# A change to a kernel

A Trainium2 kernel in Tile. Each change is traced through the code before it is run; then its result is given, and at the end why.

## The reference

~~~python
import numpy as np
import jax
import jax.numpy as jnp
def _softmax(x, axis=-1):
    return jax.nn.softmax(x, axis=axis)
def _gelu(x):
    return jax.nn.gelu(x, approximate=True)
def _silu(x):
    return jax.nn.silu(x)
def _sigmoid(x):
    return jax.nn.sigmoid(x)
def _layernorm(x, axis=-1, eps=1e-05):
    m = jnp.mean(x, axis=axis, keepdims=True)
    v = jnp.var(x, axis=axis, keepdims=True)
    return (x - m) / jnp.sqrt(v + eps)
def _scatter_add(tgt, idx, src, axis=0):
    return tgt.at[idx].add(src)
def _segment_sum(src, seg, n):
    return jax.ops.segment_sum(src, seg, n)
kernel_name = 'mk_prb_d1_jaxref_r2_d10c29'
def setup_inputs(seed: int=0):
    np.random.seed(seed)
    _w = jnp.asarray
    def _L0_attn_setup():
        import jax, jax.numpy as jnp
        import numpy as np
        B, S, D, H = (4, 1024, 512, 16)
        HD = D // H
        key = jax.random.key(seed)
        ks = jax.random.split(key, 5)
        s = 1.0 / np.sqrt(D)
        return {'x': jax.random.normal(ks[0], (B, S, D), dtype=jnp.float32), 'W_attn': jax.random.normal(ks[1], (D, 3 * D), dtype=jnp.float32) * s, 'b_attn': jnp.zeros((3 * D,), dtype=jnp.float32), 'W_proj': jax.random.normal(ks[2], (D, D), dtype=jnp.float32) * s, 'b_proj': jnp.zeros((D,), dtype=jnp.float32)}
    _L0_attn_in = _L0_attn_setup()
    def _L0_ffn_setup():
        import jax, jax.numpy as jnp
        import numpy as np
        BLOCK = 16
        _GRID = jnp.array([0.0, 0.5, 1.0, 1.5, 2.0, 3.0, 4.0, 6.0], dtype=jnp.float32)
        _MID = jnp.array([0.25, 0.75, 1.25, 1.75, 2.5, 3.5, 5.0], dtype=jnp.float32)
        def fp4_quant_dequant(x):
            shape = x.shape
            xb = x.reshape(shape[:-1] + (shape[-1] // BLOCK, BLOCK))
            scale = jnp.max(jnp.abs(xb), axis=-1, keepdims=True) / 6.0
            scale = jnp.maximum(scale, jnp.float32(1e-12))
            xn = xb / scale
            idx = jnp.searchsorted(_MID, jnp.abs(xn))
            q = _GRID[idx] * jnp.sign(xn) * scale
            return q.reshape(shape)
        def fp4_linear(x, w):
            xq = fp4_quant_dequant(x)
            wq = fp4_quant_dequant(w)
            return jnp.einsum('bsk,nk->bsn', xq, wq)
        key = jax.random.key(seed)
        k1, k2, k3, k4 = jax.random.split(key, 4)
        H, I = (512, 1408)
        x = jax.random.normal(k1, (4, 2048, H), dtype=jnp.float32)
        w_gate = jax.random.normal(k2, (I, H), dtype=jnp.float32) * 0.02
        w_up = jax.random.normal(k3, (I, H), dtype=jnp.float32) * 0.02
        w_down = jax.random.normal(k4, (H, I), dtype=jnp.float32) * 0.02
        return {'x': x, 'w_gate': w_gate, 'w_up': w_up, 'w_down': w_down}
    _L0_ffn_in = _L0_ffn_setup()
    _d = {'L0_attn_x': _L0_attn_in['x'], 'L0_attn_W_attn': _L0_attn_in['W_attn'], 'L0_attn_b_attn': _L0_attn_in['b_attn'], 'L0_attn_W_proj': _L0_attn_in['W_proj'], 'L0_attn_b_proj': _L0_attn_in['b_proj'], 'L0_ffn_w_gate': _L0_ffn_in['w_gate'], 'L0_ffn_w_up': _L0_ffn_in['w_up'], 'L0_ffn_w_down': _L0_ffn_in['w_down']}
    _x0 = _d['L0_attn_x']
    _d['L0_attn_x'] = jax.random.normal(jax.random.fold_in(jax.random.key(seed), 1), (8, 1024, 512), dtype=_x0.dtype)
    del _x0
    return _d
def reference(L0_attn_x, L0_attn_W_attn, L0_attn_b_attn, L0_attn_W_proj, L0_attn_b_proj, L0_ffn_w_gate, L0_ffn_w_up, L0_ffn_w_down):
    def _L0_attn_ref(x, W_attn, b_attn, W_proj, b_proj):
        import jax, jax.numpy as jnp
        import numpy as np
        B, S, D, H = (4, 1024, 512, 16)
        HD = D // H
        Bx, Sx, Dx = x.shape
        qkv = x @ W_attn + b_attn
        q, k, v = jnp.split(qkv, 3, axis=-1)
        q = q.reshape(Bx, Sx, H, HD).transpose(0, 2, 1, 3)
        k = k.reshape(Bx, Sx, H, HD).transpose(0, 2, 1, 3)
        v = v.reshape(Bx, Sx, H, HD).transpose(0, 2, 1, 3)
        att = jnp.einsum('bhqd,bhkd->bhqk', q, k) * HD ** (-0.5)
        causal = jnp.tril(jnp.ones((Sx, Sx), dtype=bool))
        att = jnp.where(causal[None, None], att, -jnp.inf)
        att = jax.nn.softmax(att, axis=-1)
        y = jnp.einsum('bhqk,bhkd->bhqd', att, v)
        y = y.transpose(0, 2, 1, 3).reshape(Bx, Sx, Dx)
        return y @ W_proj + b_proj
    def _L0_ffn_ref(x, w_gate, w_up, w_down):
        import jax, jax.numpy as jnp
        import numpy as np
        BLOCK = 16
        _GRID = jnp.array([0.0, 0.5, 1.0, 1.5, 2.0, 3.0, 4.0, 6.0], dtype=jnp.float32)
        _MID = jnp.array([0.25, 0.75, 1.25, 1.75, 2.5, 3.5, 5.0], dtype=jnp.float32)
        def fp4_quant_dequant(x):
            shape = x.shape
            xb = x.reshape(shape[:-1] + (shape[-1] // BLOCK, BLOCK))
            scale = jnp.max(jnp.abs(xb), axis=-1, keepdims=True) / 6.0
            scale = jnp.maximum(scale, jnp.float32(1e-12))
            xn = xb / scale
            idx = jnp.searchsorted(_MID, jnp.abs(xn))
            q = _GRID[idx] * jnp.sign(xn) * scale
            return q.reshape(shape)
        def fp4_linear(x, w):
            xq = fp4_quant_dequant(x)
            wq = fp4_quant_dequant(w)
            return jnp.einsum('bsk,nk->bsn', xq, wq)
        gate = fp4_linear(x, w_gate)
        y = fp4_linear(x, w_up)
        h = jax.nn.silu(gate) * y
        return fp4_linear(h, w_down)
    x = L0_attn_x
    xn = _layernorm(x, axis=-1)
    x = x + _L0_attn_ref(xn, L0_attn_W_attn, L0_attn_b_attn, L0_attn_W_proj, L0_attn_b_proj) + _L0_ffn_ref(xn, L0_ffn_w_gate, L0_ffn_w_up, L0_ffn_w_down)
    return x
_drawn_inputs = setup_inputs
def setup_inputs(seed=0):
    import zlib
    import numpy as np
    out = dict(_drawn_inputs(seed))
    spreads = {'L0_attn_b_attn': (0.0, 0.1), 'L0_attn_b_proj': (0.0, 0.1)}
    factors = {}
    for name, (base, spread) in spreads.items():
        noise = np.random.default_rng([zlib.crc32(name.encode()), seed]).standard_normal(out[name].shape)
        drawn = base * np.exp(spread * noise) if base else spread * noise
        out[name] = jnp.asarray(drawn.astype(out[name].dtype))
    for name, factor in factors.items():
        out[name] = (out[name] * factor).astype(out[name].dtype)
    return out
~~~

## The kernel

This version passes the check below.

~~~python
import itertools
from contextlib import ExitStack
import concourse.bass as bass
import concourse.tile as tile
from concourse import mybir
from concourse.masks import make_causal_mask, make_identity
from concourse._compat import with_exitstack
F32 = mybir.dt.float32
F32R = mybir.dt.float32r
BF16 = mybir.dt.bfloat16
I32 = mybir.dt.int32
AF = mybir.ActivationFunctionType
ALU = mybir.AluOpType
AX = mybir.AxisListType
PSUM = bass.MemoryType.PSUM
DRAM = bass.MemoryType.DRAM
P = 128
HEADS = 16
BLOCK = 16
EPS = 1e-5
MASKED = -1e30
@with_exitstack
def kernel_body(
    ctx: ExitStack,
    tc: tile.TileContext,
    x: bass.AP,
    w_attn: bass.AP,
    b_attn: bass.AP,
    w_proj: bass.AP,
    b_proj: bass.AP,
    w_gate: bass.AP,
    w_up: bass.AP,
    w_down: bass.AP,
    out: bass.AP,
):
    nc = tc.nc
    B, S, D = x.shape
    I = w_gate.shape[0]
    HD = D // HEADS
    NC = D // P
    NI = I // P
    NT = S // P
    QT = 2
    QW = QT * P
    HPC = P // HD
    HU = 2
    NU = HEADS // HU
    assert NU == NT
    QG = 4
    W = QG * P
    VW = HD + 1
    AHEAD = 10
    LAG = 5
    SCALE = HD**-0.5
    CW = 4 * P
    chunks = [(c, min(CW, I - c)) for c in range(0, I, CW)]
    const = ctx.enter_context(tc.tile_pool(name="const", bufs=1))
    p1 = ctx.enter_context(tc.tile_pool(name="p1", bufs=1))
    p2 = ctx.enter_context(tc.tile_pool(name="p2", bufs=2))
    p3 = ctx.enter_context(tc.tile_pool(name="p3", bufs=3))
    p4 = ctx.enter_context(tc.tile_pool(name="p4", bufs=4))
    p5 = ctx.enter_context(tc.tile_pool(name="p5", bufs=5))
    p8 = ctx.enter_context(tc.tile_pool(name="p8", bufs=8))
    dram = ctx.enter_context(tc.tile_pool(name="dram", bufs=3, space=DRAM))
    ps_g = ctx.enter_context(tc.tile_pool(name="ps_g", bufs=6, space=PSUM))
    ps_a = ctx.enter_context(tc.tile_pool(name="ps_a", bufs=1, space=PSUM))
    ident = const.tile([P, P], F32, name="ident")
    make_identity(nc, ident)
    mask = const.tile([P, P], F32, name="mask")
    make_causal_mask(nc, mask, mask_val=MASKED)
    power = const.tile([P, 1], F32, name="power")
    nc.gpsimd.memset(power, -0.5)
    pick_f = p1.tile([P, HPC, P], F32, name="full")
    pick = const.tile([P, HPC, P], F32R, name="pick")
    nc.gpsimd.memset(pick_f, 0.0)
    for k in range(HPC):
        nc.gpsimd.memset(pick_f[k * HD : (k + 1) * HD, k, :], 1.0)
    nc.vector.tensor_copy(pick, pick_f)
    shifts = []
    for k in range(2):
        sh = const.tile([P, QG, P], F32, name=f"shift{k}")
        nc.gpsimd.memset(sh, 0.0)
        shifts.append(sh)
    v_out = const.tile([P, QT, HEADS // 2, VW], F32, name="v")
    nc.gpsimd.memset(v_out, 1.0)
    bqk = const.tile([P, 2, NC], F32, name="bqk")
    bv = const.tile([P, NC], F32, name="bv")
    bp = const.tile([P, D], F32, name="bp")
    wgT = const.tile([P, NC, I], F32, name="wgT")
    wuT = const.tile([P, NC, I], F32, name="wuT")
    wdT = const.tile([P, NI, D], F32, name="wdT")
    wa_in = w_attn.rearrange("(c p) f -> p c f", p=P)
    wp_in = w_proj.rearrange("(c p) f -> p c f", p=P)
    clock = [0.0]
    waiting_list = []
    class Later:
        def __init__(self, us, action):
            self.due, self.action = clock[0] + us, action
            waiting_list.append(self)
        def now(self):
            if self.action is not None:
                action, self.action = self.action, None
                action()
    def passed(us):
        clock[0] += us
        for entry in [e for e in waiting_list if e.due <= clock[0]]:
            waiting_list.remove(entry)
            entry.now()
    class Ring:
        def __init__(self, pool, name, src):
            self.pool, self.name, self.src = pool, name, src
            self.cols = itertools.cycle(range(0, src.shape[2], 2 * P))
            self.loaded = []
        def load(self):
            col = next(self.cols)
            w = self.pool.tile([P, NC, 2 * P], F32, name=self.name)
            nc.sync.dma_start(out=w, in_=self.src[:, :, col : col + 2 * P])
            self.loaded.append(w)
        def take(self):
            return self.loaded.pop(0)
    ring_a = Ring(p2, "wa", wa_in)
    ring_p = Ring(p1, "wp", wp_in)
    def load_biases():
        nc.sync.dma_start(out=bv, in_=b_attn[2 * D : 3 * D].rearrange("(c p) -> p c", p=P))
        nc.sync.dma_start(out=bp, in_=b_proj.partition_broadcast(P))
        wide = p1.tile([P, NC, P], F32, name="xqT")
        nc.vector.tensor_copy(wide, bv.unsqueeze(2).broadcast_to([P, NC, P]))
        for half in range(2):
            wp = ring_p.take()
            pb = ps_g.tile([P, 2 * P], F32, name="g")
            for c in range(NC):
                nc.tensor.matmul(pb, lhsT=wide[:, c, :], rhs=wp[:, c, :], start=(c == 0), stop=(c == NC - 1))
            cols = slice(half * 2 * P, (half + 1) * 2 * P)
            nc.vector.tensor_tensor(bp[:, cols], pb, bp[:, cols], ALU.add)
            ring_p.load()
    def quantised(src, w, xs):
        nb = w // BLOCK
        blocks = lambda a: a.rearrange("p (n e) -> p n e", e=BLOCK)
        spread = lambda a: a.unsqueeze(2).broadcast_to([P, nb, BLOCK])
        scale = p4.tile([P, CW // BLOCK], F32, name="scale")[:, :nb]
        inv = p4.tile([P, CW // BLOCK], F32, name="inv")[:, :nb]
        nc.vector.tensor_reduce(scale, blocks(src), AX.X, ALU.max, apply_absolute_value=True)
        nc.vector.tensor_scalar(scale, scale, 1.0 / 6.0, 1e-12, ALU.mult, ALU.max)
        nc.vector.reciprocal(inv, scale)
        nc.vector.tensor_scalar_mul(inv, inv, 1.0 - 2.0**-24)
        step = p2.tile([P, CW], F32, name="step")[:, :w]
        nc.vector.tensor_tensor(blocks(xs), blocks(src), spread(inv), ALU.mult)
        nc.vector.tensor_scalar(
            step.bitcast(I32), xs.bitcast(I32), 0x7F800000, None, ALU.bitwise_and
        )
        nc.vector.tensor_scalar(step, step, 1.0, 1.5 * 2.0**22, ALU.max, ALU.mult)
        nc.vector.tensor_tensor(xs, xs, step, ALU.add)
        nc.vector.tensor_tensor(xs, xs, step, ALU.subtract)
        nc.vector.tensor_tensor(blocks(xs), blocks(xs), spread(scale), ALU.mult)
        return xs
    def transposed(dst, src, n, engine):
        pt = ps_g.tile([P, 512], F32, name="g")
        for i in range(n):
            nc.tensor.transpose(pt[:, i * P : (i + 1) * P], src[:, i * P : (i + 1) * P], ident)
        engine(dst, pt[:, : n * P].rearrange("p (n e) -> p n e", e=P))
    def weights_quantised():
        pieces = []
        for src, dst in ((w_gate, wgT), (w_up, wuT), (w_down, wdT)):
            rows, cols = src.shape
            for r in range(0, rows, P):
                for c in range(0, cols, CW):
                    pieces.append((src, dst, r, c, min(CW, cols - c)))
        def load(src, dst, r, c, w):
            raw = p3.tile([P, CW], F32, name="hid")[:, :w]
            nc.sync.dma_start(out=raw, in_=src[r : r + P, c : c + w])
            return raw
        loaded = [load(*piece) for piece in pieces[:2]]
        done = []
        for k, piece in enumerate(pieces):
            if k + 2 < len(pieces):
                loaded.append(load(*pieces[k + 2]))
            raw = loaded.pop(0)
            done.append((piece, quantised(raw, piece[4], raw)))
            yield 0.0
            if k > 0 or k == len(pieces) - 1:
                for (_, dst, r, c, w), wq in done[: 2 if k == len(pieces) - 1 else 1]:
                    transposed(dst[:, c // P : (c + w) // P, r : r + P], wq, w // P, nc.scalar.copy)
                done.pop(0)
            yield 0.5
    def load_tokens(tl):
        tl.xt = p2.tile([P, D], F32, name="xt")
        nc.sync.dma_start(out=tl.xt, in_=x[tl.b, tl.t * P : (tl.t + 1) * P, :])
    def normed(tl):
        xt = tl.xt
        stats = p4.tile([P, 6], F32, name="stats")
        mv = p4.tile([P, 2], F32, name="mv")
        rstd = p4.tile([P, 1], F32, name="rstd")
        nc.vector.bn_stats(stats, xt)
        nc.vector.bn_aggr(mv, stats)
        nc.vector.tensor_scalar_add(rstd, mv[:, 1:2], EPS)
        nc.gpsimd.tensor_tensor(rstd, rstd, power, ALU.pow)
        nc.vector.tensor_scalar(xt, xt, mv[:, 0:1], rstd, ALU.subtract, ALU.mult)
        if tl.n >= NT:
            tl.xs = quantised(xt, D, p1.tile([P, CW], F32, name="xs"))
    def prepare(tl):
        i = tl.t % QT
        if i == 0:
            tl.batch.xnT = p1.tile([P, NC, QW], F32, name="xnT")
        transposed(tl.batch.xnT[:, :, i * P : (i + 1) * P], tl.xt, NC, nc.scalar.copy)
        yield 0.5
        if tl.n >= NT:
            yield from keep_quantised(tl, tl.xs)
        if tl.n + 2 < N:
            load_tokens(tiles[tl.n + 2])
        if tl.n + 1 < N:
            normed(tiles[tl.n + 1])
        if i == QT - 1:
            yield from project(tl.batch, tl.t // QT)
    def prepare_late(tl):
        xt = p3.tile([P, D], F32, name="res")
        nc.sync.dma_start(out=xt, in_=x[tl.b, tl.t * P : (tl.t + 1) * P, :])
        tl.xt = xt
        yield 0.5
        normed(tl)
        xq = quantised(tl.xt, D, tl.xt)
        yield 2.0
        yield from keep_quantised(tl, xq)
    kept = []
    stored = []
    def settle(entries):
        while entries:
            entries.pop().now()
    def keep_quantised(tl, xq):
        settle(kept)
        xqT = p1.tile([P, NC, P], F32, name="xqT")
        transposed(xqT, xq, NC, nc.scalar.copy)
        tl.xq = dram.tile([P, NC, P], F32, name="xq_kept", bufs=AHEAD + LAG + 4)
        kept.append(Later(2.0, lambda: nc.sync.dma_start(out=tl.xq, in_=xqT)))
        yield 0.5
    def project(batch, g):
        xnT = batch.xnT
        for s in range(2):
            for f in range(0, NC, 2):
                wa = ring_a.take()
                pq = ps_g.tile([P, 2, QW], F32, name="g")
                for j in range(2):
                    for c in range(NC):
                        nc.tensor.matmul(
                            pq[:, j, :],
                            lhsT=wa[:, c, j * P : (j + 1) * P],
                            rhs=xnT[:, c, :],
                            start=(c == 0),
                            stop=(c == NC - 1),
                        )
                ring_a.load()
                settle(stored)
                full = p1.tile([P, 2, QW], F32, name="full")
                for j in range(2):
                    nc.scalar.activation(
                        full[:, j, :],
                        pq[:, j, :],
                        AF.Identity,
                        bias=bqk[:, s, f + j : f + j + 1],
                        scale=SCALE if s == 0 else 1.0,
                    )
                high = p1.tile([P, 2, QW], F32R, name="high")
                low = p1.tile([P, 2, QW], F32R, name="low")
                nc.vector.tensor_copy(high, full)
                nc.vector.tensor_tensor(low, full, high.bitcast(F32), ALU.subtract)
                def store(s=s, f=f, high=high, low=low):
                    for piece, part in ((0, high), (1, low)):
                        nc.sync.dma_start(
                            out=batch.qk[s, piece, f : f + 2, :, g * QW : (g + 1) * QW].rearrange("f p t -> p f t"),
                            in_=part.bitcast(F32),
                        )
                stored.append(Later(4.0, store))
                yield 3.4
        for f in range(0, NC, 2):
            wa = ring_a.take()
            pv = ps_g.tile([P, QT, 2 * P], F32, name="g")
            for i in range(QT):
                for c in range(NC):
                    nc.tensor.matmul(
                        pv[:, i, :],
                        lhsT=xnT[:, c, i * P : (i + 1) * P],
                        rhs=wa[:, c, :],
                        start=(c == 0),
                        stop=(c == NC - 1),
                    )
            ring_a.load()
            settle(stored)
            nc.scalar.copy(v_out[:, :, :, :HD], pv.rearrange("p i (h d) -> p i h d", d=HD))
            def store(h0=f * HPC):
                nc.sync.dma_start(
                    out=batch.v[g * QT : (g + 1) * QT, :, h0 : h0 + HEADS // 2, :].rearrange("t p h e -> p t h e"),
                    in_=v_out,
                )
            stored.append(Later(3.0, store))
            yield 3.4
    def load_half(un, h):
        f, r0 = un.u * HU // HPC, un.u * HU % HPC
        for name, s, pieces, lst in (("qs", 0, (0, 0, 1, 1), un.qs), ("ks", 1, (0, 1, 0, 1), un.ks)):
            tl = p5.tile([P, HU, W], F32R, name=name)
            for g, piece in enumerate(pieces):
                nc.sync.dma_start(
                    out=tl.bitcast(F32)[g * HD : (g + 1) * HD],
                    in_=un.batch.qk[s, piece, f, r0 * HD : (r0 + HU) * HD, h * W : (h + 1) * W].rearrange(
                        "(r d) t -> d r t", d=HD
                    ),
                )
            lst.append(tl)
    def load_values(un):
        for h in range(2):
            v = p4.tile([P, QG, HU, VW], F32, name="vs")
            nc.sync.dma_start(
                out=v,
                in_=un.batch.v[h * QG : (h + 1) * QG, :, un.u * HU : (un.u + 1) * HU, :].rearrange("t p h e -> p t h e"),
            )
            un.vs.append(v)
    def maxima(un):
        NK = NT * HU
        neg = p2.tile([P, NK], F32, name="neg")
        more = p2.tile([P, NK // 2], F32, name="more")
        for t in range(NT):
            Q, i = t // QG, t % QG
            for r in range(HU):
                k = t * HU + r
                for h in range(Q + 1):
                    n = W if h < Q else (i + 1) * P
                    sc = ps_g.tile([P, W], F32, name="g")
                    nc.tensor.matmul(
                        sc[:, :n],
                        lhsT=un.qs[Q][:, r, i * P : (i + 1) * P],
                        rhs=un.ks[h][:, r, :n],
                        start=True,
                        stop=True,
                    )
                    if h == Q:
                        nc.vector.tensor_tensor(sc[:, n - P : n], sc[:, n - P : n], mask, ALU.add)
                    dst = neg[:, k : k + 1] if h == 0 else more[:, k - NK // 2 : k - NK // 2 + 1]
                    nc.vector.tensor_reduce(dst, sc[:, :n], AX.X, ALU.max, negate=True)
                    yield n * 0.00044
        nc.vector.tensor_tensor(neg[:, NK // 2 :], neg[:, NK // 2 :], more, ALU.min)
        high = p2.tile([P, NK], F32R, name="neg_high")
        nc.vector.tensor_copy(high, neg)
        sh = shifts[un.n % 2]
        parts = sh.rearrange("p i (q r e) -> p q i r e", q=2, e=HD)
        as_parts = lambda a: a.rearrange("p (q i r) -> p q i r", q=2, r=HU)
        for q in range(2):
            nc.vector.tensor_copy(parts[:, q, :, :, 0], as_parts(high.bitcast(F32))[:, q])
            nc.vector.tensor_tensor(
                parts[:, q, :, :, 1], as_parts(neg)[:, q], as_parts(high.bitcast(F32))[:, q], ALU.subtract
            )
        yield 0.6
        pt = ps_g.tile([P, W], F32, name="g")
        for i in range(QG):
            nc.tensor.transpose(pt[:, i * P : (i + 1) * P], sh[:, i, :], ident)
        un.shT = p2.tile([P, W], F32R, name="shT")
        nc.scalar.copy(un.shT, pt)
        yield 0.5
    def weigh(un):
        f, r0 = un.u * HU // HPC, un.u * HU % HPC
        for Q in range(2):
            y = ps_a.tile([P, W], F32, name="y")
            last = (Q + 1) * QG - 1
            waiting = []
            def weighted():
                spent = 0.35
                for j, r, pr, q0 in waiting:
                    h, jj = j // QG, j % QG
                    nc.tensor.matmul(
                        y[r * 2 * HD : r * 2 * HD + VW, q0:],
                        lhsT=un.vs[h][:, jj, r, :],
                        rhs=pr[:, q0:],
                        start=(j == 0),
                        stop=(j == last),
                        skip_group_check=True,
                    )
                    spent += (W - q0) * 0.00088
                return spent
            for j in range(last + 1):
                h, jj = j // QG, j % QG
                q0 = jj * P if h == Q else 0
                fresh = []
                for r in range(HU):
                    w = ps_g.tile([P, W], F32, name="g")
                    nc.tensor.matmul(
                        w[:, q0:], lhsT=pick[:, Q * HU + r, :], rhs=un.shT[:, q0:], start=True, stop=False
                    )
                    nc.tensor.matmul(
                        w[:, q0:],
                        lhsT=un.ks[h][:, r, jj * P : (jj + 1) * P],
                        rhs=un.qs[Q][:, r, q0:],
                        start=False,
                        stop=True,
                    )
                    pr = p8.tile([P, W], F32, name="pr")
                    nc.scalar.activation(pr[:, q0:], w[:, q0:], AF.Exp)
                    if h == Q:
                        nc.gpsimd.affine_select(
                            out=pr[:, q0 : q0 + P],
                            in_=pr[:, q0 : q0 + P],
                            compare_op=ALU.is_ge,
                            fill=0.0,
                            base=0,
                            pattern=[[1, P]],
                            channel_multiplier=-1,
                        )
                    fresh.append((j, r, pr, q0))
                yield (W - q0) * 0.00044 * 4
                if j % 2 == 1 and waiting:
                    yield weighted()
                    waiting = []
                waiting += fresh
            yield weighted()
            yu = p2.tile([P, W], F32, name="yu")
            for r in range(HU):
                nc.scalar.copy(yu[r * 2 * HD : r * 2 * HD + VW, :], y[r * 2 * HD : r * 2 * HD + VW, :])
            def store(Q=Q, yu=yu):
                for r in range(HU):
                    rows = (r0 + r) * HD
                    nc.sync.dma_start(
                        out=un.batch.y[f, rows : rows + HD, Q * W : (Q + 1) * W],
                        in_=yu[r * 2 * HD : r * 2 * HD + HD, :],
                    )
                    nc.sync.dma_start(
                        out=un.batch.sums[un.u, r : r + 1, Q * W : (Q + 1) * W],
                        in_=yu[r * 2 * HD + HD : r * 2 * HD + VW, :],
                    )
                if Q == 1:
                    Later(8.0, invert)
            Later(4.0, store)
            yield 0.0
        def invert():
            flat = HU * S // P
            over = lambda a: a.rearrange("r (p e) -> (r p) e", e=flat)
            z = p2.tile([P, flat], F32, name="z")
            nc.sync.dma_start(out=z, in_=over(un.batch.sums[un.u]))
            nc.vector.reciprocal(z, z)
            Later(12.0, lambda: nc.sync.dma_start(out=over(un.batch.inverses[un.u]), in_=z))
    def network(tiles):
        def turn(job):
            job.hqT = p2.tile([P, CW // P, P], F32, name="hqT")
            transposed(job.hqT[:, : job.w // P, :], job.hq, job.w // P, nc.scalar.copy)
            yield 0.5
        def down(job):
            tl = job.tl
            if job.i0 == 0:
                tl.acc = ps_a.tile([P, D], F32, name="acc")
                tl.xr = p3.tile([P, D], F32, name="res")
                nc.sync.dma_start(out=tl.xr, in_=x[tl.b, tl.t * P : (tl.t + 1) * P, :])
                nc.gpsimd.tensor_tensor(tl.xr, tl.xr, bp, ALU.add)
            for j in range(job.w // P):
                i = job.i0 // P + j
                nc.tensor.matmul(
                    tl.acc, lhsT=job.hqT[:, j, :], rhs=wdT[:, i, :], start=(i == 0), stop=(i == NI - 1)
                )
                if j % 2 == 1 or j == job.w // P - 1:
                    yield 0.86 * (j % 2 + 1)
            if i == NI - 1:
                xr = tl.xr
                nc.vector.tensor_tensor(xr, tl.acc, xr, ALU.add)
                tl.part = dram.tile([P, D], F32, name="part_kept", bufs=NT + 6)
                Later(8.0, lambda: nc.sync.dma_start(out=tl.part, in_=xr))
            yield 0.1
        def product(job, wT):
            job.g = ps_g.tile([P, CW], F32, name="g")
            for c in range(NC):
                nc.tensor.matmul(
                    job.g[:, : job.w],
                    lhsT=job.tl.xqT[:, c, :],
                    rhs=wT[:, c, job.i0 : job.i0 + job.w],
                    start=(c == 0),
                    stop=(c == NC - 1),
                )
            return 3.4 * job.w / CW
        def gated(job):
            job.hid = p3.tile([P, CW], F32, name="hid")[:, : job.w]
            nc.scalar.activation(job.hid, job.g[:, : job.w], AF.Silu)
        def hidden(job):
            nc.vector.tensor_tensor(job.hid, job.hid, job.g[:, : job.w], ALU.mult)
            job.hq = quantised(job.hid, job.w, job.hid)
        def load(tl):
            tl.xqT = p3.tile([P, NC, P], F32, name="xqT_in")
            nc.sync.dma_start(out=tl.xqT, in_=tl.xq)
        def jobs():
            load(tiles[0])
            for tl, following in zip(tiles, tiles[1:] + [None]):
                if following is not None:
                    Later(4.0, lambda following=following: load(following))
                for i0, w in chunks:
                    yield Job(tl, i0, w)
        stream = jobs()
        older = []
        while True:
            pair = [job for job in (next(stream, None), next(stream, None)) if job is not None]
            if not pair and not older:
                return
            if pair:
                yield sum([product(job, wgT) for job in pair])
            for job in pair:
                gated(job)
            if older:
                yield from down(older[0])
            for k, job in enumerate(pair):
                spent = product(job, wuT)
                hidden(job)
                yield spent
                if k == 0 and older[1:]:
                    yield from turn(older[1])
            if older[1:]:
                if not pair:
                    yield from turn(older[1])
                yield from down(older[1])
            if pair:
                yield 0.5
                yield from turn(pair[0])
            older = pair
    def finish(tl):
        t = tl.t
        def load_part():
            part = p3.tile([P, D], F32, name="res")
            nc.sync.dma_start(out=part, in_=tl.part)
            return part
        yT = p1.tile([P, NC, P], F32, name="yT")
        nc.sync.dma_start(out=yT, in_=tl.batch.y[:, :, t * P : (t + 1) * P].rearrange("f p t -> p f t"))
        inv = p1.tile([P, NC, P], F32, name="inv_y")
        for r in range(HPC):
            nc.sync.dma_start(
                out=inv[r * HD : (r + 1) * HD],
                in_=tl.batch.inverses.rearrange("u h t -> (u h) t")
                .rearrange("(f r) t -> r f t", r=HPC)[r, :, t * P : (t + 1) * P]
                .partition_broadcast(HD),
            )
        nc.vector.tensor_tensor(yT, yT, inv, ALU.mult)
        yield 3.0
        part = load_part() if tl.part is not None else None
        for half in range(2):
            po = ps_g.tile([P, 2 * P], F32, name="g")
            cols = slice(half * 2 * P, (half + 1) * 2 * P)
            wp = ring_p.take()
            for c in range(NC):
                nc.tensor.matmul(po, lhsT=yT[:, c, :], rhs=wp[:, c, :], start=(c == 0), stop=(c == NC - 1))
            ring_p.load()
            if part is None:
                part = load_part()
            nc.vector.tensor_tensor(part[:, cols], po, part[:, cols], ALU.add)
            yield 1.7
        Later(6.0, lambda: nc.sync.dma_start(out=out[tl.b, t * P : (t + 1) * P, :], in_=part))
    class Batch:
        def __init__(self):
            self.qk = dram.tile([2, 2, NC, P, S], F32, name="qk_kept")
            self.v = dram.tile([NT, P, HEADS, VW], F32, name="v_kept")
            self.y = dram.tile([NC, P, S], F32, name="y_kept")
            self.sums = dram.tile([NU, HU, S], F32, name="sums_kept")
            self.inverses = dram.tile([NU, HU, S], F32, name="inv_kept")
    class Job:
        def __init__(self, tl, i0, w):
            self.tl, self.i0, self.w = tl, i0, w
    class Tile:
        def __init__(self, n):
            self.n, self.b, self.t = n, n // NT, n % NT
            self.part = None
    class Unit:
        def __init__(self, n):
            self.n, self.b, self.u = n, n // NU, n % NU
            self.qs, self.ks, self.vs = [], [], []
    def run(step):
        for cost in step:
            passed(cost)
    def merge(streams):
        live = [[0.0, total, step] for step, total in streams]
        while live:
            s = min(live, key=lambda s: s[0] / s[1])
            try:
                cost = next(s[2])
                s[0] += cost
                passed(cost)
            except StopIteration:
                live.remove(s)
    def up_to(step, total):
        spent = 0.0
        while spent < total:
            try:
                cost = next(step)
            except StopIteration:
                return
            spent += cost
            yield cost
    N = B * NT
    tiles = [Tile(n) for n in range(N)]
    units = [Unit(n) for n in range(N)]
    batches = []
    def begin(n):
        tl = tiles[n]
        if tl.t == 0:
            batches.append(Batch())
        tl.batch = batches[tl.b]
        return prepare(tl)
    with tc.manual_schedule(
        engines={mybir.EngineType.PE, mybir.EngineType.Activation, mybir.EngineType.SP}
    ):
        load_tokens(tiles[0])
        load_tokens(tiles[1])
        nc.sync.dma_start(out=bqk, in_=b_attn[0 : 2 * D].rearrange("(s c p) -> p s c", p=P, c=NC))
        nc.vector.tensor_scalar_mul(bqk[:, 0, :], bqk[:, 0, :], SCALE)
        ring_a.load()
        ring_a.load()
        normed(tiles[0])
        PIECES = sum((w.shape[0] // P) * -(-w.shape[1] // CW) for w in (w_gate, w_up, w_down))
        EARLY = PIECES // 3
        weights_steps = weights_quantised()
        head = itertools.chain(*[begin(n) for n in range(NT)])
        merge([(head, 10.7 * NT), (up_to(weights_steps, EARLY * 0.5), EARLY * 0.5)])
        for un in units:
            un.batch = None
        for n in range(3):
            units[n].batch = batches[0]
        ring_p.load()
        for n, h in ((0, 0), (0, 1), (1, 0)):
            load_half(units[n], h)
        load_values(units[0])
        net = network(tiles)
        TILE = sum(2 * 3.4 * w / CW + w / P * 0.86 + 0.85 for _, w in chunks)
        def first_maxima():
            yield 3.0
            yield from maxima(units[0])
        merge([(itertools.chain(begin(NT), begin(NT + 1)), 22.0), (first_maxima(), 8.0)])
        load_biases()
        for n in range(N):
            streams = []
            if n + 2 < N:
                units[n + 2].batch = batches[units[n + 2].b]
            def loads(n=n):
                if n + 1 < N:
                    load_half(units[n + 1], 1)
                if n + 2 < N:
                    load_half(units[n + 2], 0)
                if n + 1 < N:
                    load_values(units[n + 1])
            Later(1.0, loads)
            if n + AHEAD < N:
                streams.append((begin(n + AHEAD), 21.5 if n % QT == QT - 1 else 4.0))
            if n >= NT + 1:
                streams.append((finish(tiles[n - NT - 1]), 6.4))
            streams.append((weigh(units[n]), 19.0))
            if n >= LAG:
                streams.append((up_to(net, TILE), TILE))
            else:
                part = (PIECES - EARLY) / LAG * 0.5
                streams.append((up_to(weights_steps, part + 0.01), part))
                for tl in tiles[n * NT // LAG : (n + 1) * NT // LAG]:
                    streams.append((prepare_late(tl), 1.5))
            if n + 1 < N:
                streams.append((maxima(units[n + 1]), 6.5))
            merge(streams)
        left = [finish(tiles[n]) for n in range(N - NT - 1, N)]
        for n in range(N - LAG, N):
            count = 1 if n in (N - LAG, N - 1) else 2
            some, left = left[:count], left[count:]
            merge([(up_to(net, TILE), TILE), (itertools.chain(*some), 6.4 * count)])
        next(left[0])
        run(net)
        for step in left:
            run(step)
        passed(100.0)
_INS = [
    "L0_attn_x",
    "L0_attn_W_attn",
    "L0_attn_b_attn",
    "L0_attn_W_proj",
    "L0_attn_b_proj",
    "L0_ffn_w_gate",
    "L0_ffn_w_up",
    "L0_ffn_w_down",
]
_OUTS = [((8, 1024, 512), "float32")]
def kernel(**inputs):
    import numpy as _np
    import concourse.bacc as _bacc
    import concourse.tile as _tile
    from concourse import mybir as _mybir
    from concourse.bass_utils import run_bass_kernel_spmd as _run
    nc = _bacc.Bacc("TRN2", target_bir_lowering=False, num_devices=1)
    arrays, args = {}, []
    for name in _INS:
        a = _np.ascontiguousarray(inputs[name])
        arrays[f"in_{name}_dram"] = a
        args.append(nc.dram_tensor(f"in_{name}_dram", a.shape, _mybir.dt.from_np(a.dtype), kind="ExternalInput").ap())
    for i, (shape, dtype) in enumerate(_OUTS):
        dt = _mybir.dt.from_np(_np.dtype(dtype))
        args.append(nc.dram_tensor(f"out_{i}_dram", shape, dt, kind="ExternalOutput").ap())
    with _tile.TileContext(nc) as tc:
        kernel_body(tc, *args)
    r = _run(nc, [arrays], core_ids=[0])
    got = tuple(r.results[0][f"out_{i}_dram"] for i in range(len(_OUTS)))
    return got[0]
~~~

## The check

Each version is built for the chip and then run in the instruction-level simulator with its race detector on. The run must end, and the outputs must be finite and agree with the reference within bounds. A version can fail by a data race, a semaphore race, a deadlock, NaN or inf, wrong values, a read of memory that it has not written, or a refusal by the build. The simulator fills memory that was never written with NaN and refuses most reads of bytes that still belong to an earlier tile. Tile gives a tile its slot at its first write; tiles of one tag take their slots in the order in which the code first writes them, while other ready work may be reordered; a deadlock over slots is found when the kernel is built.

## Change 1, to the kernel above

~~~diff
--- before.py
+++ after.py
@@ -50,7 +50,7 @@
     W = QG * P
     VW = HD + 1
     AHEAD = 10
-    LAG = 5
+    LAG = 8
     SCALE = HD**-0.5
     CW = 4 * P
     chunks = [(c, min(CW, I - c)) for c in range(0, I, CW)]
@@ -61,7 +61,7 @@
     p4 = ctx.enter_context(tc.tile_pool(name="p4", bufs=4))
     p5 = ctx.enter_context(tc.tile_pool(name="p5", bufs=5))
     p8 = ctx.enter_context(tc.tile_pool(name="p8", bufs=8))
-    dram = ctx.enter_context(tc.tile_pool(name="dram", bufs=3, space=DRAM))
+    dram = ctx.enter_context(tc.tile_pool(name="dram", bufs=4, space=DRAM))
     ps_g = ctx.enter_context(tc.tile_pool(name="ps_g", bufs=6, space=PSUM))
     ps_a = ctx.enter_context(tc.tile_pool(name="ps_a", bufs=1, space=PSUM))
     ident = const.tile([P, P], F32, name="ident")
@@ -107,18 +107,22 @@
             waiting_list.remove(entry)
             entry.now()
     class Ring:
-        def __init__(self, pool, name, src):
-            self.pool, self.name, self.src = pool, name, src
+        def __init__(self, pool, name, src, count=None):
+            self.pool, self.name, self.src, self.count = pool, name, src, count
             self.cols = itertools.cycle(range(0, src.shape[2], 2 * P))
             self.loaded = []
         def load(self):
+            if self.count is not None:
+                self.count -= 1
+                if self.count < 0:
+                    return
             col = next(self.cols)
             w = self.pool.tile([P, NC, 2 * P], F32, name=self.name)
             nc.sync.dma_start(out=w, in_=self.src[:, :, col : col + 2 * P])
             self.loaded.append(w)
         def take(self):
             return self.loaded.pop(0)
-    ring_a = Ring(p2, "wa", wa_in)
+    ring_a = Ring(p2, "wa", wa_in, B * NT // QT * 3 * D // (2 * P))
     ring_p = Ring(p1, "wp", wp_in)
     def load_biases():
         nc.sync.dma_start(out=bv, in_=b_attn[2 * D : 3 * D].rearrange("(c p) -> p c", p=P))
@@ -133,7 +137,7 @@
             cols = slice(half * 2 * P, (half + 1) * 2 * P)
             nc.vector.tensor_tensor(bp[:, cols], pb, bp[:, cols], ALU.add)
             ring_p.load()
-    def quantised(src, w, xs):
+    def quantised(src, w, xs, spreader=None):
         nb = w // BLOCK
         blocks = lambda a: a.rearrange("p (n e) -> p n e", e=BLOCK)
         spread = lambda a: a.unsqueeze(2).broadcast_to([P, nb, BLOCK])
@@ -144,14 +148,15 @@
         nc.vector.reciprocal(inv, scale)
         nc.vector.tensor_scalar_mul(inv, inv, 1.0 - 2.0**-24)
         step = p2.tile([P, CW], F32, name="step")[:, :w]
-        nc.vector.tensor_tensor(blocks(xs), blocks(src), spread(inv), ALU.mult)
+        spreader = spreader or nc.vector
+        spreader.tensor_tensor(blocks(xs), blocks(src), spread(inv), ALU.mult)
         nc.vector.tensor_scalar(
             step.bitcast(I32), xs.bitcast(I32), 0x7F800000, None, ALU.bitwise_and
         )
         nc.vector.tensor_scalar(step, step, 1.0, 1.5 * 2.0**22, ALU.max, ALU.mult)
         nc.vector.tensor_tensor(xs, xs, step, ALU.add)
         nc.vector.tensor_tensor(xs, xs, step, ALU.subtract)
-        nc.vector.tensor_tensor(blocks(xs), blocks(xs), spread(scale), ALU.mult)
+        spreader.tensor_tensor(blocks(xs), blocks(xs), spread(scale), ALU.mult)
         return xs
     def transposed(dst, src, n, engine):
         pt = ps_g.tile([P, 512], F32, name="g")
@@ -175,7 +180,7 @@
             if k + 2 < len(pieces):
                 loaded.append(load(*pieces[k + 2]))
             raw = loaded.pop(0)
-            done.append((piece, quantised(raw, piece[4], raw)))
+            done.append((piece, quantised(raw, piece[4], raw, nc.gpsimd)))
             yield 0.0
             if k > 0 or k == len(pieces) - 1:
                 for (_, dst, r, c, w), wq in done[: 2 if k == len(pieces) - 1 else 1]:
@@ -433,6 +438,9 @@
             nc.sync.dma_start(out=z, in_=over(un.batch.sums[un.u]))
             nc.vector.reciprocal(z, z)
             Later(12.0, lambda: nc.sync.dma_start(out=over(un.batch.inverses[un.u]), in_=z))
+    def load(tl):
+        tl.xqT = p3.tile([P, NC, P], F32, name="xqT_in")
+        nc.sync.dma_start(out=tl.xqT, in_=tl.xq)
     def network(tiles):
         def turn(job):
             job.hqT = p2.tile([P, CW // P, P], F32, name="hqT")
@@ -455,8 +463,8 @@
             if i == NI - 1:
                 xr = tl.xr
                 nc.vector.tensor_tensor(xr, tl.acc, xr, ALU.add)
-                tl.part = dram.tile([P, D], F32, name="part_kept", bufs=NT + 6)
-                Later(8.0, lambda: nc.sync.dma_start(out=tl.part, in_=xr))
+                tl.part = dram.tile([P, D], F32, name="part_kept", bufs=NT + 8)
+                tl.stored = Later(8.0, lambda: nc.sync.dma_start(out=tl.part, in_=xr))
             yield 0.1
         def product(job, wT):
             job.g = ps_g.tile([P, CW], F32, name="g")
@@ -468,18 +476,15 @@
                     start=(c == 0),
                     stop=(c == NC - 1),
                 )
-            return 3.4 * job.w / CW
+                if c % 2 == 1:
+                    yield 1.7 * job.w / CW
         def gated(job):
             job.hid = p3.tile([P, CW], F32, name="hid")[:, : job.w]
             nc.scalar.activation(job.hid, job.g[:, : job.w], AF.Silu)
         def hidden(job):
             nc.vector.tensor_tensor(job.hid, job.hid, job.g[:, : job.w], ALU.mult)
             job.hq = quantised(job.hid, job.w, job.hid)
-        def load(tl):
-            tl.xqT = p3.tile([P, NC, P], F32, name="xqT_in")
-            nc.sync.dma_start(out=tl.xqT, in_=tl.xq)
         def jobs():
-            load(tiles[0])
             for tl, following in zip(tiles, tiles[1:] + [None]):
                 if following is not None:
                     Later(4.0, lambda following=following: load(following))
@@ -491,16 +496,15 @@
             pair = [job for job in (next(stream, None), next(stream, None)) if job is not None]
             if not pair and not older:
                 return
-            if pair:
-                yield sum([product(job, wgT) for job in pair])
+            for job in pair:
+                yield from product(job, wgT)
             for job in pair:
                 gated(job)
             if older:
                 yield from down(older[0])
             for k, job in enumerate(pair):
-                spent = product(job, wuT)
+                yield from product(job, wuT)
                 hidden(job)
-                yield spent
                 if k == 0 and older[1:]:
                     yield from turn(older[1])
             if older[1:]:
@@ -511,9 +515,11 @@
                 yield 0.5
                 yield from turn(pair[0])
             older = pair
+    resident = []
     def finish(tl):
         t = tl.t
         def load_part():
+            tl.stored.now()
             part = p3.tile([P, D], F32, name="res")
             nc.sync.dma_start(out=part, in_=tl.part)
             return part
@@ -533,10 +539,11 @@
         for half in range(2):
             po = ps_g.tile([P, 2 * P], F32, name="g")
             cols = slice(half * 2 * P, (half + 1) * 2 * P)
-            wp = ring_p.take()
+            wp = resident[half] if resident else ring_p.take()
             for c in range(NC):
                 nc.tensor.matmul(po, lhsT=yT[:, c, :], rhs=wp[:, c, :], start=(c == 0), stop=(c == NC - 1))
-            ring_p.load()
+            if not resident:
+                ring_p.load()
             if part is None:
                 part = load_part()
             nc.vector.tensor_tensor(part[:, cols], po, part[:, cols], ALU.add)
@@ -573,15 +580,16 @@
                 passed(cost)
             except StopIteration:
                 live.remove(s)
-    def up_to(step, total):
+    def up_to(step, total, over=[0.0]):
+        total += over[0]
         spent = 0.0
         while spent < total:
-            try:
-                cost = next(step)
-            except StopIteration:
+            cost = next(step, None)
+            if cost is None:
                 return
             spent += cost
             yield cost
+        over[0] = total - spent
     N = B * NT
     tiles = [Tile(n) for n in range(N)]
     units = [Unit(n) for n in range(N)]
@@ -603,10 +611,10 @@
         ring_a.load()
         normed(tiles[0])
         PIECES = sum((w.shape[0] // P) * -(-w.shape[1] // CW) for w in (w_gate, w_up, w_down))
-        EARLY = PIECES // 3
+        EARLY = PIECES // 2
         weights_steps = weights_quantised()
         head = itertools.chain(*[begin(n) for n in range(NT)])
-        merge([(head, 10.7 * NT), (up_to(weights_steps, EARLY * 0.5), EARLY * 0.5)])
+        merge([(head, 10.7 * NT), (up_to(weights_steps, EARLY * 0.5, [0.0]), EARLY * 0.5)])
         for un in units:
             un.batch = None
         for n in range(3):
@@ -622,7 +630,13 @@
             yield from maxima(units[0])
         merge([(itertools.chain(begin(NT), begin(NT + 1)), 22.0), (first_maxima(), 8.0)])
         load_biases()
+        late = [0.01]
         for n in range(N):
+            if n == N - AHEAD + 1:
+                for half in range(2):
+                    wp = p2.tile([P, NC, 2 * P], F32, name="wa")
+                    nc.sync.dma_start(out=wp, in_=wp_in[:, :, half * 2 * P : (half + 1) * 2 * P])
+                    resident.append(wp)
             streams = []
             if n + 2 < N:
                 units[n + 2].batch = batches[units[n + 2].b]
@@ -636,28 +650,28 @@
             Later(1.0, loads)
             if n + AHEAD < N:
                 streams.append((begin(n + AHEAD), 21.5 if n % QT == QT - 1 else 4.0))
-            if n >= NT + 1:
-                streams.append((finish(tiles[n - NT - 1]), 6.4))
+            if n >= LAG + 2:
+                streams.append((finish(tiles[n - LAG - 2]), 6.4))
             streams.append((weigh(units[n]), 19.0))
             if n >= LAG:
                 streams.append((up_to(net, TILE), TILE))
             else:
                 part = (PIECES - EARLY) / LAG * 0.5
-                streams.append((up_to(weights_steps, part + 0.01), part))
+                streams.append((up_to(weights_steps, part, late), part))
+                if n == LAG - 1:
+                    Later(20.0, lambda: load(tiles[0]))
                 for tl in tiles[n * NT // LAG : (n + 1) * NT // LAG]:
                     streams.append((prepare_late(tl), 1.5))
             if n + 1 < N:
                 streams.append((maxima(units[n + 1]), 6.5))
             merge(streams)
-        left = [finish(tiles[n]) for n in range(N - NT - 1, N)]
-        for n in range(N - LAG, N):
-            count = 1 if n in (N - LAG, N - 1) else 2
-            some, left = left[:count], left[count:]
-            merge([(up_to(net, TILE), TILE), (itertools.chain(*some), 6.4 * count)])
-        next(left[0])
+        for n in range(N, N + LAG):
+            some = [finish(tiles[m]) for m in ([n - LAG - 2] if n == N else []) + [n - LAG - 1]]
+            merge([(up_to(net, TILE), TILE), (itertools.chain(*some), 6.4 * len(some))])
+        end = finish(tiles[N - 1])
+        passed(next(end))
         run(net)
-        for step in left:
-            run(step)
+        run(end)
         passed(100.0)
 _INS = [
     "L0_attn_x",
~~~

### Trace

1. Hunks in order.
 - `LAG` 5→8: alters `xq_kept` bufs (19→22), the start of the network, and the shares of `prepare_late`.
 - `dram` bufs 3→4: the per-batch DRAM tiles.
 - `Ring` gets `count`; `ring_a` is limited.
 - `quantised` gets `spreader`; weight pieces use `nc.gpsimd` for two multiplies.
 - `load(tl)` moves out of `network`; tile 0 is loaded by a `Later(20.0, ...)` at n = 7.
 - `part_kept` bufs 14→16; `tl.stored` is kept and forced in `load_part`.
 - `product` becomes a generator that yields after c = 1 and c = 3.
 - `finish` may use `resident` weights, held in tag `wa`.
 - `up_to` carries its overshoot in `over`.
 - `EARLY` is PIECES//2; `finish` runs for tile n-10; the tail is rewritten.

2. Ring count. `B * NT // QT * 3 * D // (2 * P)` = 8·8//2 = 32, ·3 = 96, ·512//256 = 192. `project` runs 32 times and takes 4 + 2 = 6 each, so 192 takes. Load 192 leaves count 0 and is issued; loads 193 and 194 return. No `pop(0)` meets an empty list. Closed.

3. Resident weights. They are written at n = 64-10+1 = 55. The last `begin(n + AHEAD)` is n = 53 (tile 63), whose `project` makes the last take. Both `wa` slots therefore have all their readers earlier in PE order. Shape [P, NC, 2P] matches the tag, and `half` picks columns 0 and 256. Each `finish` of the main loop completes inside one `merge`, so none straddles the switch. One `wp` tile stays loaded and unread; nothing waits on it. Closed.

4. Weight pieces. 11 + 11 + 4·3 = 34, EARLY = 17. The early call uses a fresh `[0.0]` and budget 8.5, exactly 17 pieces. Late: part = 17/8·0.5 = 1.0625. At n = 0 the budget is 1.0725, spent 1.5, carry -0.4275. After n = 7 the cumulative budget is 8.51 against 8.5 of remaining cost, so the generator is exhausted. `wgT`, `wuT` and `wdT` are complete before the network's first product at n = 8.

5. Does GpSimd accept the moved multiplies? `xs` is tag `hid` in SBUF; `inv` and `scale` are SBUF too. The Trainium skill's PSUM page forbids GpSimd only PSUM here, and no operand is there. Vector and GpSimd alternate on the same bytes, an ordinary tracked dependency. `load(k+2)` is a fourth `hid` tile against 3 slots and waits for the transposes of piece k-1. The `yield 0.0` leaves this stream's ratio the minimum, so those transposes come next in program order, and they need only piece k-1's quantisation. No cycle.

6. Does tile 0's `xqT` exist before `product`? At n = 7 (odd) the merge spends about 21.5 + 19 + 6.5 and more, well over 20, so `load(tiles[0])` fires there. Its `xq` was written by n = 1. Later tiles are loaded 4.0 after the preceding tile's first job, earlier than their own first product, since at least one preceding chunk pair's work lies between. Closed.

7. `xq_kept`: written by the end of n = 7 are tiles 8..17 and 0..7, 18 tiles. At n ≥ 8 the live range is about n-7..n+10, 18 tiles. `part_kept` holds a part for roughly one iteration, far below 16. Per-batch `y_kept` lives from n = 8b to 8b+17: three live at most.

8. PSUM with the yielding `product`. Two `g` tiles may be held until `gated`. Every other user of `ps_g` that runs beside the network (`weigh`, `maxima`, `project`, `finish`, `transposed`) issues its evacuation before its next yield. That leaves 4 slots whose release never needs a later PE instruction. Each accumulation group owns its bank: c = 0 starts it, c = 2, 3 continue it, and foreign matmuls in between write other banks. The skill's PSUM page limits `first_mm` clearing to the output's bank × quadrants. Closed.

9. Is `tl.part` set before `load_part`, which now dereferences `tl.stored`? TILE = 6.8·2.75 + 11·0.86 + 3·0.85 = 30.71. Pair 0 costs 14.6. Pair 1 costs 5.95+3.54+6.45+3.54+1.0 = 20.48. Pair 2 reaches tile 0's last down at 5.95+2.58. Total 43.61, or 1.42 TILE: within n = 9. Tile 1: 54.70 + 20.22 = 74.92, or 2.44 TILE: within n = 10. Three steady pairs cost 20.48+19.62+21.32 = 61.42 = 2 TILE, so there is no drift with the carried `over`. Tile m is ready in iteration m+9, and `finish(m)` runs at m+10 in the main loop.

10. The tail is tighter, since `finish(n-9)` shares an iteration with its own part. For n = 65..71 `finish` yields 3.0 first, ratio 3/6.4 = 0.469. The part's last cost lands at 0.420 (even) or 0.440 (odd), less any overshoot. `merge` calls the smaller ratio, so the network gets its next call and sets `tl.part` before 0.469 is resumed. At n = 64 the chain reaches tile 55's check at (6.4+3)/12.8 = 0.734. Finally 63: `next(end)`, then `run(net)`, then `run(end)`. Main finishes reach tile 53, n = 64 takes 54 and 55, and n = 65..71 take 56..62. All covered.

11. Could the part be read before its store? `tl.stored.now()` issues the store DMA first when 8.0 has not passed; the load then follows on the same DRAM tile. The DMA page says a queue does not order two DMAs, but this is a tracked tile dependency with a semaphore. A second firing finds `action` None.

12. `res`, 3 slots. Live are the current `xr`, perhaps the preceding one awaiting its store, and one finish `part`. In the tail, the previous `part`'s 6.0 elapses by ratio 0.469 of about 37 units (17); at n = 64, from 0.5 to 0.734 gives about 10 units. `prepare_late` ends at n = 7, before the network allocates. Three suffice.

13. Batch 7's inverses: 4 + 8 + 12 = 24 units after unit 63; n = 64 spends 43.5, and `finish(56)` reads at n = 65. The final `passed(100.0)` flushes the last output store. Closed.

14. Weighing. The riskiest new access is `tl.stored.now()` in the tail, with margin 0.440 against 0.469. The ratio rule `s = min(live, key=lambda s: s[0] / s[1])`, with `over[0] = total - spent`, closes it. Arithmetic results are unchanged apart from engine placement. No fault was found, so a pass is forecast; the residual risk is slot pressure under the longer PSUM holds.

Verdict before the run: it passes the check (chance of passing: 87 in 100).

### Result

The version passed the check.

## Why change 1 passed

A near version produced NaN or inf:

~~~text
NonfiniteError: part_kept_34844 has 65536 nan elements, 100%
~~~

From that version to this one:

~~~diff
--- before.py
+++ after.py
@@ -465,5 +465,5 @@
                 nc.vector.tensor_tensor(xr, tl.acc, xr, ALU.add)
                 tl.part = dram.tile([P, D], F32, name="part_kept", bufs=NT + 8)
-                Later(8.0, lambda: nc.sync.dma_start(out=tl.part, in_=xr))
+                tl.stored = Later(8.0, lambda: nc.sync.dma_start(out=tl.part, in_=xr))
             yield 0.1
         def product(job, wT):
@@ -520,4 +520,5 @@
         t = tl.t
         def load_part():
+            tl.stored.now()
             part = p3.tile([P, D], F32, name="res")
             nc.sync.dma_start(out=part, in_=tl.part)
~~~

The tail is the tight place. `finish(tiles[n - LAG - 1])` runs in the same `merge` that completes that tile's feed-forward part. Its first yield of 3.0 puts it at 3/6.4 = 0.469. The network sets `tl.part` after a cost that lands at about 0.420 or 0.440 of TILE = 30.71, less the overshoot carried in `over`. That ratio order makes the name exist, but not the bytes: the store is deferred by `Later(8.0, ...)`, and less than 4 units of clock pass between the two points (about 3.5 for even tiles, where the carried overshoot is 1.55, and about 1.1 for odd ones). The same holds for tile 63, where `run(end)` follows a last network cost of 0.1 and the 3.0 of `passed(next(end))`.

`tl.stored.now()` issues the pending store before the load from `tl.part`, so Tile sees a write and then a read of one DRAM tile and orders them. The rule comes from the code: program order is the order in which the Python issues the DMAs.

The near version lacks only the saved handle and this call. Its message reports `part_kept_34844` with 65536 NaN elements, 100%, which is 128 × 512: a whole tile read before any write. Which tile it was is not named; tile 56, the first such one, is likely. The earlier kernel's main loop ran `finish` about three iterations after the part, and its `up_to` never paid back an overshoot, so the network ran ahead of its budget before the tail; both gave the store time to be issued. In this version's main loop, tile m is finished one iteration after its part, which is still enough.

The trace in hindsight. The forecast was right. Step 11 decided it: it asks whether the part could be read before its store, and closes this with `tl.stored.now()`. Steps 9 and 10 place the danger correctly. The recount agrees: 14.6 + 20.48 + 8.53 = 43.61, then 74.92, three pairs at 61.42, and 0.440 against 0.469. Step 14 credits the ratio rule, which secures the existence of `tl.part`; step 11 supplies the store. The pass settles the doubts about slot pressure under the longer PSUM holds and the `res` slots, as far as build and simulator go. Timing on a chip is not run.

To carry over. When a consumer is moved closer to a producer whose store is issued by a deferred callback, check that the callback has been issued before the load, not merely that the tile's name is set; walk the tail iterations and the very last tile with the clock's real costs.
